# A change to a kernel

A Trainium2 kernel in raw Bass. Each change is traced through the code before it is run; then its result is given, and at the end why.

## The inputs

From the reference program:

~~~python
kernel_name = 'mk_early_fusion_d1_tok_img1024_r4_8d2848'
~~~

The reference program's inputs, by name, type and shape:

~~~text
x: float32 [16, 3, 96, 96]
txt: float32 [16, 128, 256]
L0_tok_W: float32 [768, 256]
L0_tok_b: float32 [256]
L0_tok_cls_token: float32 [1, 1, 256]
L0_attn_W_qkv: float32 [768, 256]
L0_attn_W_o: float32 [256, 256]
L0_ffn_router_w: float32 [256, 8]
L0_ffn_w1: float32 [8, 256, 1024]
L0_ffn_b1: float32 [8, 1024]
L0_ffn_w2: float32 [8, 1024, 256]
L0_ffn_b2: float32 [8, 256]
L0_ffn_gamma: float32 [8, 256]
L0_ffn_beta: float32 [8, 256]
~~~

## The kernel

This version passes the check below. Parts that the changes do not touch are left out, as marked.

~~~python
from contextlib import ExitStack
import numpy as np
import concourse.bass as bass
from concourse import mybir
F32 = mybir.dt.float32
F16 = mybir.dt.float16
BF16 = mybir.dt.bfloat16
I32 = mybir.dt.int32
U32 = mybir.dt.uint32
ALU = mybir.AluOpType
ACT = mybir.ActivationFunctionType
AX = mybir.AxisListType
P = 128
NB, CH, IMG, PATCH = 16, 3, 96, 16
# ... lines 15 to 17 left out
D = 256
KD = D // P
TXT = 128
S = 1 + NPATCH + TXT
SR = S + 1
TAIL = S - P
HEAD = 1 + NPATCH
NH, DK = 16, 16
PAIRS = NH // 2
E, FF = 8, 1024
KF = FF // P
N = NB * S
# ... lines 30 to 36 stand in the diff
LN1_EPS = 1e-5
MOE_EPS = 1e-6
MSCALE = 16.0
TAIL_UNITS = [(0, 3, 3), (6, 1, 1)]
ST_UNITS = [(0, 3), (3, 3), (6, 2)]
SLOT = 64
def wait_apart(eng, sem, value, stood):
    if not isinstance(value, int):
        value = eng.to_reg(value)
    eng.wait_ge(stood, 1)
    eng.wait_ge(sem, value)
# ... lines 48 to 50 left out
    def __call__(self, ins, alone=False):
# ... lines 52 to 57 left out
def stage_attention(nc, a, wts):
    W1H, W1L, W2H, W2L = wts
    with ExitStack() as ctx:
        sb = lambda n, s, d: ctx.enter_context(nc.sbuf_tensor(n, s, d))
        ps = lambda n, s, d=F32: ctx.enter_context(nc.psum_tensor(n, s, d))
        sem = lambda n: ctx.enter_context(nc.semaphore(n))
# ... lines 64 to 73 left out
        wq_h = sb("wq_h", [P, KD, 3 * D], F16)
        wq_l = sb("wq_l", [P, KD, 3 * D], F16)
        wo_h = sb("wo_h", [P, KD, D], F16)
        wo_l = sb("wo_l", [P, KD, D], F16)
        rw = sb("rw", [P, KD, E], F32)
        mhalf = sb("mhalf", [P, 2, 1], F32)
# ... lines 80 to 85 left out
        xh = sb("xh", [P, KD, 2 * P], F16)
        xl = sb("xl", [P, KD, 2 * P], F16)
# ... lines 88 to 93 left out
        QA = sb("QA", [P, 2, PAIRS, SR], F16)
# ... lines 95 to 101 left out
        PH = sb("PH", [P, 2, PAIRS, S], F16)
        PL = PT[:, :, :, :].rearrange("p a j t -> p (a j t)").bitcast(F16)\
# ... lines 104 to 109 left out
        ohl = sb("ohl", [P, 2, KD, 2 * P], F16)
        oh, ol = ohl[:, 0], ohl[:, 1]
        x2T = ohl[:, :, :, :].rearrange("p a k t -> p (a k t)").bitcast(F32).rearrange("p (k t) -> p k t", k=KD)
# ... lines 113 to 160 left out
        def await_(eng, name, value):
            if isinstance(value, int) and value <= 0:
                return
            eng.wait_ge(s[name], value)
# ... lines 165 to 177 left out
        def _(sp):
# ... lines 179 to 185 left out
            def load_rows(dst, b, landed):
                sp.dma_start(dst[0:1, 0, :], a["cls"].rearrange("a b d -> (a b) d")).then_inc(landed, 16)
                sp.dma_start(dst[1:HEAD, 0, :], a["pe_rows"][bass.ds(b * NPATCH, NPATCH), :]).then_inc(landed, 16)
                sp.dma_start(dst[HEAD:P, 0, :], txt[bass.ds(b * TXT, P - HEAD), :]).then_inc(landed, 16)
                sp.dma_start(dst[0:TAIL, 1, :], txt[bass.ds(b * TXT + P - HEAD, TAIL), :]).then_inc(landed, 16)
            def load_w1(b):
                sp.dma_start(stg[:, :].rearrange("p (a f) -> p a f", a=1),
                             a["w1"].rearrange("e (k p) f -> p (e k) f", p=P)[:, bass.ds(b, 1), :]).then_inc(s["wst"], 16)
            def load_w2(b):
                sp.dma_start(stg[:, :].rearrange("p (a f) -> p a f", a=4),
                             a["w2"].rearrange("e (k p) f -> p (e k) f", p=P)[:, bass.ds(b * 4, 4), :]).then_inc(s["wst"], 16)
            def move_maxima(b, par):
                sp.wait_ge(s["mt_ok"], 2 * b + 2)
                rows = QA[48:113:64, par]
                sp.dma_start(rows[:, :, 0:P], mT_m[:, :]).then_inc(s["mrow"], 16)
# ... lines 201 to 204 left out
            def store_h2(b):
                sp.wait_ge(s["h2_ok"], b + 1)
                sp.dma_start(a["out"][bass.ds(b * S, P), :], HR[:, 0, :]).then_inc(s["h2_out"], 16)
                sp.dma_start(a["out"][bass.ds(b * S + P, TAIL), :], HR[0:TAIL, 1, :]).then_inc(s["h2_out"], 16)
# ... lines 209 to 215 left out
            def one(b, par):
                if there(b + 1):
                    await_(sp, "xn_ok", b + 1)
                    load_rows(H, b + 1, s["h_in"])
                if there(b) and there(b - 1):
                    await_(sp, "wlo", 2 * b)
# ... lines 222 to 224 left out
                if there(b - 2):
                    normed, stored = b - 2, 32 * (b - 2)
                    if not isinstance(b, int):
                        normed, stored = sp.to_reg(normed), sp.to_reg(stored)
                    await_(sp, "x2_ok", normed)
                    await_(sp, "h2_out", stored)
                    load_rows(HR, b - 2, s["hr_in"])
                if there(b):
                    await_(sp, "wlo", 2 * b + 1)
# ... lines 234 to 239 left out
        def _(pool):
# ... lines 241 to 255 left out
            def rsqrt(ve, rs, done, wanted, b):
                pool.wait_ge(s[wanted], b + 1)
                nc.gpsimd.tensor_tensor(rs[:, :, :], ve[:, :, :], mhalf[:, :, :], ALU.pow).then_inc(s[done], 1)
            def rope(b):
                pool.wait_ge(s["rt_ok"], 3 * b + 3)
                await_(pool, "hi_ok", 4 * b)
                nc.gpsimd.tensor_tensor(rt1[:, :, :], rt1[:, :, :], rt2[:, :, :], ALU.add).then_inc(s["rope_ok"], 1)
            def lows(b):
                pool.wait_ge(s["hi_ok"], 4 * b + 4)
                r = rt1[:, :, :].rearrange("p a (q h d) -> p a q h d", q=2, h=NH)
                for q, slot in ((0, 2), (1, 1)):
                    nc.gpsimd.tensor_tensor(blk[:, :, q, :, slot * DK:(slot + 1) * DK], r[:, :, q],
                                            blk[:, :, q, :, 0:DK], ALU.subtract).then_inc(s["lo_ok"], 1)
# ... lines 269 to 280 left out
            def weights_low(b):
                pool.wait_ge(s["ph_ok"], 3 * b + 2)
                nc.gpsimd.tensor_tensor(PL[:, 1], PT[:, 1], PH[:, 1], ALU.subtract).then_inc(s["pl_odd_ok"], 1)
                pool.wait_ge(s["ph_ok"], 3 * b + 3)
                nc.gpsimd.tensor_tensor(PLt[0:TAIL], PTt[0:TAIL], PHt[0:TAIL], ALU.subtract).then_inc(s["pl_odd_ok"], 1)
            def gates(b):
                pool.wait_ge(s["ed_ok"], b + 1)
                await_(pool, "scattered", 64 * b)
                nc.gpsimd.tensor_tensor(e1[:, :, :], ed[:, :, :], consts[:, 0:1].rearrange("p (o a) -> p o a", o=1).to_broadcast([P, 2, 1]),
                                        ALU.add).then_inc(s["gate_step"], 1)
                pool.wait_ge(s["gate_step"], 4 * b + 1)
                nc.gpsimd.tensor_tensor(XR[:, :, 0, D:D + 1], e1[:, :, :],
                                        consts[:, 1:2].rearrange("p (o a) -> p o a", o=1).to_broadcast([P, 2, 1]),
                                        ALU.pow).then_inc(s["gate_step"], 1)
                pool.wait_ge(s["gate_step"], 4 * b + 2)
                nc.gpsimd.tensor_tensor(XR[:, :, 1, D:D + 1], XR[:, :, 0, D:D + 1], ed[:, :, :], ALU.mult).then_inc(s["gate_step"], 1)
                step = consts[:, 2:3].rearrange("p (o a) -> p o a", o=1).to_broadcast([P, 2, 2])
                nc.gpsimd.tensor_tensor(dest[:, :, :], dest[:, :, :], step, ALU.add).then_inc(s["gate_step"], 1)
                pool.wait_ge(s["gate_step"], 4 * b + 4)
                nc.gpsimd.tensor_tensor(XR[:, :, :, D + 1:D + 2].rearrange("p a c o -> p a (c o)"), dest[:, :, :],
                                        consts[:, 3:4].rearrange("p (o a) -> p o a", o=1).to_broadcast([P, 2, 2]), ALU.add).then_inc(s["row_ok"], 1)
# ... lines 302 to 331 left out
        def _(act):
            act.dma_start(pw, a["tok_w"].rearrange("(k p) d -> p k d", p=P)).then_inc(s["tokw_in"], 16)
            act.dma_start(pb, a["tok_b"].rearrange("(a d) -> a d", a=1).to_broadcast([P, D])).then_inc(s["tokb_in"], 16)
# ... lines 335 to 337 left out
            nc.scalar.activation(wq_h[:, :, :], wq32, ACT.Copy, scale=WSCALE).then_inc(s["wcv"], 1)
            nc.scalar.activation(wo_h[:, :, :], wo32, ACT.Copy, scale=WSCALE).then_inc(s["wcv"], 1)
            act.wait_ge(s["cleared"], 1)
            act.wait_ge(s["wcv"], 4)
            def x_high(b):
                act.wait_ge(s["xT_ps"], b + 1)
                nc.scalar.activation(xh[:, :, :], A6[:, :].rearrange("p (k t) -> p k t", k=KD), ACT.Copy).then_inc(s["xh_ok"], 1)
            def v_copy(b, par):
                act.wait_ge(s["v_ps"], b + 1)
                await_(act, "pv_ps", b - 1)
                nc.scalar.activation(VH[:, par, :, :, 0:DK], A6[:, :].rearrange("p (a h d) -> p a h d", a=2, h=NH),
                                     ACT.Copy, scale=VSCALE / WSCALE).then_inc(s["v_ok"], 1)
            def highs(b):
                act.wait_ge(s["rope_ok"], b + 1)
                await_(act, "qa_ps", 4 * b)
                r = rt1[:, :, :].rearrange("p a (q h d) -> p a q h d", q=2, h=NH)
                for q, slot in ((0, 0), (1, 0), (0, 1), (1, 2)):
                    nc.scalar.activation(blk[:, :, q, :, slot * DK:(slot + 1) * DK], r[:, :, q], ACT.Copy).then_inc(s["hi_ok"], 1)
            def qa_evac(b, par, q):
                for u in range(2):
                    act.wait_ge(s["qa_ps"], 4 * b + 2 * q + u + 1)
                    await_(act, "st_ps", 8 * (b - 1))
                    src = AQ[:, u, :].bitcast(F16)[:, 0:4 * SR].rearrange("p (j t) -> p j t", j=4)[:, :, 0:S]
                    nc.scalar.activation((QA, KA)[q][:, par, 4 * u:4 * u + 4, 0:S], src, ACT.Copy).then_inc(s["qa_ev"], 1)
            def exps(b):
                await_(act, "pv_ps", b)
# ... lines 364 to 377 left out
            def weights_high(b):
                for odd in range(2):
                    act.wait_ge(s["sel_ok"], 7 * b + 5 + odd)
                    nc.scalar.activation(PH[:, odd], PT[:, odd], ACT.Copy).then_inc(s["ph_ok"], 1)
                act.wait_ge(s["sel_ok"], 7 * b + 7)
                nc.scalar.activation(PHt[0:TAIL], PTt[0:TAIL], ACT.Copy).then_inc(s["ph_ok"], 1)
            def w_high(b, which):
                act.wait_ge(s["wst"], 32 * b + 16 * which + 16)
                n, high = ((1, W1H), (4, W2H))[which]
                nc.scalar.activation(high[:, bass.ds(b * n, n), :], stg[:, :].rearrange("p (a f) -> p a f", a=n),
                                     ACT.Copy, scale=WSCALE).then_inc(s["whi"], 1)
            def o_high(b):
                act.wait_ge(s["ot_ps"], b + 1)
                nc.scalar.activation(oh, A7[:, :].rearrange("p (k t) -> p k t", k=KD), ACT.Copy).then_inc(s["oh_ok"], 1)
            def x2_turned(b):
                act.wait_ge(s["x2t_ps"], b + 1)
                nc.scalar.activation(x2T, A7[:, :].rearrange("p (k t) -> p k t", k=KD), ACT.Copy).then_inc(s["x2t_ok"], 1)
            def x2_copy(b):
                act.wait_ge(s["x2_ok"], b + 1)
                nc.scalar.activation(XR[:, :, 1, 0:D], XR[:, :, 0, 0:D], ACT.Copy).then_inc(s["x2b_ok"], 1)
            def logits_copy(b):
                act.wait_ge(s["lg_ps"], b + 1)
                nc.scalar.activation(lg[:, :, :], A7[:, 0:2 * E].rearrange("p (a e) -> p a e", a=2), ACT.Copy).then_inc(s["lgc_ok"], 1)
# ... lines 401 to 431 left out
        def _(dve):
            dve.wait_ge(s["wcv"], 2)
            nc.vector.scalar_tensor_tensor(out=wq_l[:, :, :], in0=wq32, scalar=WSCALE, in1=wq_h[:, :, :],
                                           op0=ALU.mult, op1=ALU.subtract).then_inc(s["wcv"], 1)
            nc.vector.scalar_tensor_tensor(out=wo_l[:, :, :], in0=wo32, scalar=WSCALE, in1=wo_h[:, :, :],
                                           op0=ALU.mult, op1=ALU.subtract).then_inc(s["wcv"], 1)
            dve.wait_ge(s["tokb_in"], 16)
            for t, (r0, n) in enumerate(tok_tiles):
                dve.wait_ge(s["emb_mm"], t + 1)
                nc.vector.tensor_tensor(emb[0:n, t, :], acc[t][0:n, :], pb[0:n, :], ALU.add).then_inc(s["emb_ok"], 1)
# ... lines 442 to 461 left out
            def norm1_apply(b):
                await_(dve, "rope_ok", b)
                dve.wait_ge(s["rs1_ok"], b + 1)
                normed(H, mv1, rs1, xn).then_inc(s["xn_ok"], 1)
            def x_low(b):
                dve.wait_ge(s["xh_ok"], b + 1)
                nc.vector.tensor_tensor(xl[:, :, :], A6[:, :].rearrange("p (k t) -> p k t", k=KD), xh[:, :, :],
                                        ALU.subtract).then_inc(s["xl_ok"], 1)
            def rotate(b):
                dve.wait_ge(s["qk_ps"], 2 * b + 2)
                await_(dve, "lo_ok", 2 * b)
# ... lines 473 to 478 left out
                nc.vector.tensor_tensor(rt1[:, :, :].rearrange("p a (h n) -> p a h n", n=DK),
                                        AQ[:, :, :].rearrange("p a (h n) -> p a h n", n=DK), cs, ALU.mult).then_inc(s["rt_ok"], 1)
                for even in range(2):
                    nc.vector.tensor_tensor(heads(rt2[:, :, :])[:, :, :, :, even], heads(AQ[:, :, :])[:, :, :, :, 1 - even],
                                            table(sinT, even), ALU.mult).then_inc(s["rt_ok"], 1)
            def maxima(b):
                u = 0
                for r in range(2):
                    for odd in range(2):
                        u += 1
                        dve.wait_ge(s["s_ps"], 8 * b + u)
                        nc.vector.tensor_reduce(mx_m[:, odd, 4 * r:4 * r + 4],
                                                AS[odd][:, :].rearrange("p (j t) -> p j t", j=4), AX.X, ALU.max).then_inc(s["s_max"], 1)
                for c0, (a0, n, gap) in zip((0, 6), TAIL_UNITS):
                    for odd in range(2):
                        u += 1
                        dve.wait_ge(s["s_ps"], 8 * b + u)
                        nc.vector.tensor_reduce(mx_t[:, c0 + odd * n:c0 + odd * n + n],
                                                AS[odd][:, 0:n * S].rearrange("p (j t) -> p j t", j=n), AX.X, ALU.max).then_inc(s["s_max"], 1)
            def weights_low(b):
                dve.wait_ge(s["ph_ok"], 3 * b + 1)
                nc.vector.tensor_tensor(PL[:, 0], PT[:, 0], PH[:, 0], ALU.subtract).then_inc(s["pl_ok"], 1)
            def v_low(b, par):
                dve.wait_ge(s["v_ok"], b + 1)
                nc.vector.scalar_tensor_tensor(out=VL[:, par, :, :, 0:DK], in0=A6[:, :].rearrange("p (a h d) -> p a h d", a=2, h=NH),
                                               scalar=VSCALE / WSCALE, in1=VH[:, par, :, :, 0:DK],
                                               op0=ALU.mult, op1=ALU.subtract).then_inc(s["vl_ok"], 1)
            def maxima_turned(b):
                dve.wait_ge(s["mt_ps"], b + 1)
                nc.vector.tensor_scalar(mT_m[:, :], AS[0][0:2 * PAIRS, 0:P], -1.0 / MSCALE, None, ALU.mult).then_inc(s["mt_ok"], 1)
                nc.vector.tensor_scalar(mT_t[:, :], AS[0][0:8, P:2 * P], -1.0 / MSCALE, None, ALU.mult).then_inc(s["mt_ok"], 1)
            def w_low(b, which):
                dve.wait_ge(s["whi"], 2 * b + which + 1)
                n, high, low = ((1, W1H, W1L), (4, W2H, W2L))[which]
                nc.vector.scalar_tensor_tensor(out=low[:, bass.ds(b * n, n), :], in0=stg[:, :].rearrange("p (a f) -> p a f", a=n),
                                               scalar=WSCALE, in1=high[:, bass.ds(b * n, n), :],
                                               op0=ALU.mult, op1=ALU.subtract).then_inc(s["wlo"], 1)
            RS = 11
            def o_norm(b):
                dve.wait_ge(s["pv_ps"], b + 1)
                await_(dve, "ot_ps", b)
# ... lines 520 to 523 left out
                for half, n in ((0, P), (1, TAIL)):
                    nc.vector.tensor_tensor(On[0:n, half, :].rearrange("p (h d) -> p h d", h=NH), sums[half][0:n, :, 0:DK],
                                            rec[0:n, half, :].rearrange("p (h a) -> p h a", a=1).to_broadcast([n, NH, DK]),
                                            ALU.mult).then_inc(s["on_ok"], 1)
            def o_low(b):
                dve.wait_ge(s["oh_ok"], b + 1)
                nc.vector.tensor_tensor(ol, A7[:, :].rearrange("p (k t) -> p k t", k=KD), oh,
                                        ALU.subtract).then_inc(s["ol_ok"], 1)
            def residual(b, link):
                dve.wait_ge(s["pj_ps"], b + 1)
                dve.wait_ge(s["hr_in"], 64 * b + 64)
                nc.vector.scalar_tensor_tensor(out=HR[:, :, :], in0=A7[:, :].rearrange("p (a t) -> p a t", a=2),
                                               scalar=1.0 / WSCALE, in1=HR[:, :, :], op0=ALU.mult, op1=ALU.add).then_inc(s["h2_ok"], 1)
                dve.wait_ge(s["h2_ok"], b + 1)
                stats(link, HR, st2, mv2, ve2).then_inc(s["ve2_ok"], 1)
            def norm2_apply(b):
                await_(dve, "scattered", 64 * b)
                dve.wait_ge(s["rs2_ok"], b + 1)
                normed(HR, mv2, rs2, XR[:, :, 0, 0:D]).then_inc(s["x2_ok"], 1)
            def choose(b, link):
# ... lines 544 to 550 left out
                nc.vector.tensor_tensor(df[:, :, :], m8[:, :, 1:2], m8[:, :, 0:1], ALU.subtract).then_inc(s["df_ok"], 1)
# ... lines 552 to 610 left out
        def _(pe):
            mm = nc.tensor.matmul
# ... lines 613 to 632 left out
            def x_turn(b):
                pe.wait_ge(s["xn_ok"], b + 1)
                await_(pe, "vl_ok", b)
                turn(A6, xn, "xT_ps")
            def project_qk(b, half):
                if half == 0:
                    pe.wait_ge(s["xl_ok"], b + 1)
                    await_(pe, "qa_ev", 4 * b)
# ... lines 641 to 665 left out
            def wait_bank(b, u):
                await_(pe, "s_max", 8 * b + (u - 2))
            def scores(b, par):
                pe.wait_ge(s["qa_ev"], 4 * b + 4)
                await_(pe, "mt_ok", 2 * b)
                u = 0
                for r in range(2):
                    for odd in range(2):
# ... lines 674 to 678 left out
                        rows = slice(64 * odd, 64 * odd + 64)
# ... lines 680 to 683 left out
                for a0, n, gap in TAIL_UNITS:
                    for odd in range(2):
# ... lines 686 to 690 left out
                        rows = slice(64 * odd, 64 * odd + 64)
# ... lines 692 to 701 left out
            def scores_turned(b, par, units):
                for u in units:
                    odd = u % 2
                    rows = slice(64 * odd, 64 * odd + 64)
                    if u >= 2:
                        wait_apart(pe, s["exp_ok"], 8 * b + u - 1, s["cleared"])
                    elif u == 0:
                        await_(pe, "on_ok", 4 * b)
# ... lines 710 to 720 left out
            def values(b, par):
                w = DK + 1
                pe.wait_ge(s["vl_ok"], b + 1)
                for odd in range(2):
                    pe.wait_ge(*((s["pl_ok"], b + 1), (s["pl_odd_ok"], 2 * b + 1))[odd])
                    for h in range(odd, NH, 2):
                        wh, wl = PH[:, odd, h // 2, 0:P], PL[:, odd, h // 2, 0:P]
                        out = AT[0][:, h * w:(h + 1) * w]
                        mm(out, wh, VH[:, par, 0, h, :], start=True, stop=False, skip_group_check=True)
                        mm(out, wh, VL[:, par, 0, h, :], start=False, stop=False, skip_group_check=True)
                        mm(out, wl, VH[:, par, 0, h, :], start=False, stop=True, skip_group_check=True)
            def values_tail(b, par):
                w = DK + 1
                pe.wait_ge(s["pl_odd_ok"], 2 * b + 2)
                for h in range(NH):
                    odd, j = h % 2, h // 2
                    out = AT[1][0:TAIL, h * w:(h + 1) * w]
                    for n, wh, wl, half in ((P, PH[:, odd, j, P:S], PL[:, odd, j, P:S], 0),
                                            (TAIL, PHt[0:TAIL, odd, j, :], PLt[0:TAIL, odd, j, :], 1)):
                        mm(out, wh, VH[0:n, par, half, h, :], start=(half == 0), stop=False, skip_group_check=True)
                        mm(out, wh, VL[0:n, par, half, h, :], start=False, stop=False, skip_group_check=True)
                        ins = mm(out, wl, VH[0:n, par, half, h, :], start=False, stop=(half == 1), skip_group_check=True)
                ins.then_inc(s["pv_ps"], 1)
            def o_turn(b):
                pe.wait_ge(s["on_ok"], 4 * b + 4)
                await_(pe, "slot_ok", b)
                turn(A7, On, "ot_ps")
            def project(b):
                pe.wait_ge(s["ol_ok"], b + 1)
                for half in range(2):
                    for k in range(KD):
                        t = slice(half * P, half * P + P)
                        ins = three(A7[:, half * D:(half + 1) * D], oh[:, k, t], ol[:, k, t], wo_h[:, k, :], wo_l[:, k, :],
                                    k == 0, k == KD - 1)
# ... lines 755 to 758 left out
            def logits(b):
                pe.wait_ge(s["x2t_ok"], b + 1)
                for half in range(2):
                    for k in range(KD):
                        ins = mm(A7[:, half * E:(half + 1) * E], x2T[:, k, half * P:(half + 1) * P], rw[:, k, :],
                                 start=(k == 0), stop=(k == KD - 1))
                ins.then_inc(s["lg_ps"], 1)
            def ranks(b):
                pe.wait_ge(s["cnt_ok"], b + 1)
                for half in range(2):
                    out = A7[:, 32 + half * E:32 + (half + 1) * E]
                    mm(out, upper[:, :], cnt[:, half, :], start=True, stop=False)
                    ins = mm(out, ones_b[:, 0:1].to_broadcast([P, P]), runb[:, half, :], start=False, stop=True)
# ... lines 772 to 811 left out
RING = 4
FB = 2
def stage_experts(nc, a, wts):
    W1H, W1L, W2H, W2L = wts
    with ExitStack() as ctx:
        sb = lambda n, s, d: ctx.enter_context(nc.sbuf_tensor(n, s, d))
        sem = lambda n: ctx.enter_context(nc.semaphore(n))
        ident = sb("ident2", [P, P], F32)
        ones = sb("ones2", [P, P], F32)
        gam = sb("gam", [P, E, D], F32)
        bet = sb("bet", [P, E, D], F32)
# ... lines 823 to 836 stand in the diff
        ends = sb("ends", [1, E], I32)
        X = sb("X", [P, RING, 2, XROW], F32)
        gd = sb("gd", [P, RING, 2, 2], F32)
        xh = sb("xh2", [P, 2, KD, TR], F16)
        xl = sb("xl2", [P, 2, KD, TR], F16)
        hf = sb("hf", [P, KF, TR], F32)
        hh = sb("hh", [P, 2, KF, TR], F16)
        hl = sb("hl", [P, 2, KF, TR], F16)
        xb = sb("xb", [P, 2, 2, D], F32)
        r = sb("r", [P, 2, D], F32)
        st = sb("st", [P, 2, 6], F32)
        mv = sb("mv", [P, 2, 2], F32)
        rs = sb("rs", [P, 2, 1], F32)
        rg = sb("rg", [P, 2, 1], F32)
# ... lines 851 to 856 stand in the diff
        HP = [ctx.enter_context(nc.psum_tensor(f"HP{i}", [P, FB, TR], F32)) for i in range(KF // FB)]
        OP = [ctx.enter_context(nc.psum_tensor(f"OP{i}", [P, 2, D], F32)) for i in range(2)]
        names = ("ve_ok rs_ok half_ok c_in params_in ends_ok tab tot_ps pad_ok pads xt_ps xh_ok xl_ok gd_ok h_ps h_ok hh_ok hl_ok o_ps xb_ok r_ok "
                 "setup_step norm_step2 nrm_ok scaled_ok y_ok y_out").split()
        s = {n: sem(n) for n in names}
        x_in = [sem(f"x_in_{i}") for i in range(RING)]
        block = ctx.enter_context(nc.Block())
# ... lines 864 to 870 stand in the diff
            for t in range(fours * RING, TILES + 3):
# ... lines 872 to 877 stand in the diff
            eng.wait_ge(sem_, value)
        def expert_of(eng, t):
            return eng.value_load(table[0:1, bass.ds(t, 1)], min_val=0, max_val=E - 1)
        def x_arrived(eng, t, c):
            eng.wait_ge(x_in[c], 16 * (t // RING + 1) if isinstance(t, int) else (t + (RING - c)) * (16 // RING))
        def two_halves(rows):
            return rows.rearrange("(h p) c -> p h c", p=P)
        pads = pad[:, :].rearrange("p (h c) -> p h c", h=2)
        def store_pads(eng, experts):
            for e in experts:
                z = eng.value_load(ends[0:1, e:e + 1], min_val=0, max_val=E * REG - TR)
                eng.dma_start(two_halves(a["slots"][bass.ds(z, TR), :]), pads).then_inc(s["pads"], 16)
        @block.sync
        def _(sp):
            for dst, n in ((tc_, "tile_c"), (ident, "ident"), (b1s, "b1_t"), (pad, "pad")):
                sp.dma_start(dst[:, :], a[n]).then_inc(s["c_in"], 16)
            sp.wait_ge(s["c_in"], 16 * 4)
            sp.dma_start(two_halves(a["slots"][E * REG:E * REG + TR, :]), pads).then_inc(s["pads"], 16)
            sp.wait_ge(s["ends_ok"], 1)
            store_pads(sp, range(E // 2))
            sp.wait_ge(s["tab"], 1)
            sp.wait_ge(s["pads"], 16 * (E + 1))
            def load(t, c):
                row = sp.value_load(table[0:1, bass.ds(t + TILES, 1)], min_val=0, max_val=E * REG)
                free = t - (RING - 1)
                if not isinstance(t, int):
                    free = sp.to_reg(free)
# ... lines 905 to 911 stand in the diff
            rounds(sp, one)
        @block.tensor
        def _(pe):
            mm = nc.tensor.matmul
            pe.wait_ge(s["pad_ok"], 1)
            mm(XT[0][:, 0, 0:E], ones[:, :], a["total"][:, :], start=True, stop=True).then_inc(s["tot_ps"], 1)
            pe.wait_ge(s["c_in"], 16 * 4)
            pe.wait_ge(s["tab"], 1)
            def turn(t, c):
# ... lines 921 to 931 stand in the diff
                    for f in range(FB):
                        for k in range(KD):
# ... lines 934 to 948 stand in the diff
                            pe.wait_ge(s["hl_ok"], (KF // FB) * t + f // FB + 1)
                        wh = W2H[:, :, :].rearrange("p a f -> p (a f)")[:, bass.ds(e * (KF * D) + f * D, D)]
                        wl = W2L[:, :, :].rearrange("p a f -> p (a f)")[:, bass.ds(e * (KF * D) + f * D, D)]
                        mm(OP[par][:, half, :], hh[:, par, f, rows], wh, start=(f == 0), stop=False)
                        mm(OP[par][:, half, :], hh[:, par, f, rows], wl, start=False, stop=False)
                        ins = mm(OP[par][:, half, :], hl[:, par, f, rows], wh, start=False, stop=(f == KF - 1))
                ins.then_inc(s["o_ps"], 1)
            turn(0, 0)
            expert = {}
            def one(t, c):
                before = (c - 1) % RING
# ... lines 960 to 963 left out
                if there(t) and there(t + 1):
                    turn(t + 1, (c + 1) % RING)
# ... lines 966 to 970 left out
        @block.scalar
        def _(act):
            act.wait_ge(s["c_in"], 16 * 4)
            act.wait_ge(s["ends_ok"], 1)
            store_pads(act, range(E // 2, E))
            for dst, n in ((b2s, "b2"), (gam, "gamma"), (bet, "beta")):
                act.dma_start(dst[:, :, :].rearrange("p e d -> p (e d)"),
                              a[n].rearrange("(o e) d -> o (e d)", o=1).to_broadcast([P, E * D])).then_inc(s["params_in"], 16)
            act.wait_ge(s["tab"], 1)
# ... lines 980 to 992 stand in the diff
                if bank == 0:
# ... lines 994 to 1000 stand in the diff
                    x_high(t + 1, (c + 1) % RING)
                if there(t):
                    e = expert_of(act, t)
                    for bank in range(KF // FB):
                        gelu(t, c, bank, e)
                        gelu_high(t, c, bank)
            rounds(act, one)
        @block.vector
        def _(dve):
            link = Chain(dve, s["setup_step"], 0)
            nc.vector.memset(ones[:, :], 1.0).then_inc(s["pad_ok"], 1)
# ... lines 1012 to 1037 stand in the diff
            link(ins)
            link(nc.vector.tensor_scalar(tf[:, 2, :], tf[:, 2, :], -float(E * REG), float(E * REG), ALU.mult, ALU.add))
            link(nc.vector.tensor_tensor(tf[:, 1, :], tf[:, 1, :], tf[:, 2, :], ALU.add))
            nc.vector.tensor_copy(table[:, :], tf[:, 0:2, :].rearrange("o a t -> o (a t)")).then_inc(s["tab"], 1)
# ... lines 1042 to 1085 stand in the diff
                ins.then_inc(s["y_ok"], 1)
            dve.wait_ge(s["params_in"], 16 * 3)
            x_low(0, 0)
            def one(t, c):
                link = Chain(dve, s["norm_step2"], (t - 2) * CH, s["tab"])
                c2 = (c - 2) % RING
                if there(t) and there(t + 1):
                    x_low(t + 1, (c + 1) % RING)
                if there(t - 2):
                    residual(t - 2, c2, link)
                if there(t):
                    gelu_low(t, c, (0, 1))
                if there(t - 2):
                    normed(t - 2, c2, link)
                if there(t):
                    gelu_low(t, c, (2, 3))
                if there(t - 2):
                    shifted(t - 2, c2)
            rounds(dve, one)
        @block.gpsimd
        def _(pool):
            nc.gpsimd.memset(mhalf[:, :, :], -0.5).then_inc(s["half_ok"], 1)
# ... lines 1108 to 1136 stand in the diff
                if there(t - 2):
                    rsqrt(t - 2)
                if there(t - 3):
                    scatter(t - 3, (c - 3) % RING)
# ... lines 1141 to 1147 stand in the diff
        with ExitStack() as w:
            sb = lambda n, s: w.enter_context(nc.sbuf_tensor(n, s, F16))
            wts = (sb("W1H", [P, E * KD, FF]), sb("W1L", [P, E * KD, FF]),
                   sb("W2H", [P, E * KF, D]), sb("W2L", [P, E * KF, D]))
            stage_attention(nc, a, wts)
            stage_experts(nc, a, wts)
def constants():
    def bf16_bits(v):
        return (np.ascontiguousarray(v, dtype=np.float32).view(np.uint32) >> 16).astype(np.uint16)
    c = {}
    c["ident"] = np.eye(P, dtype=np.float32)
    c["ident_h"] = np.eye(P, dtype=np.float16)
    c["ident_b"] = bf16_bits(np.eye(P))
    q = np.arange(P)
    m = np.where(q[None, :] > q[:, None], np.float32(NEG), np.float32(0))
    c["mask_m"] = bf16_bits(m)
    mt = np.zeros((P, S), np.float32)
# ... lines 1165 to 1168 left out
    inv = (np.float32(10000.0) ** (np.arange(0, DK, 2, dtype=np.float32) / np.float32(DK))).astype(np.float32)
    ang = (np.arange(S, dtype=np.float32)[:, None] / inv[None, :]).astype(np.float32)
    cos, sin = np.cos(ang).astype(np.float32), np.sin(ang).astype(np.float32)
    ct = np.zeros((P, 2, DK // 2, 2), np.float32)
    st = np.zeros_like(ct)
    for half, n in ((0, P), (1, TAIL)):
# ... lines 1175 to 1178 left out
    c["cosT"] = (ct / np.float32(WSCALE)).reshape(P, 2, DK)
    c["sinT"] = (st / np.float32(WSCALE)).reshape(P, 2, DK)
    c["upper"] = bf16_bits(np.triu(np.ones((P, P), np.float32), 1))
    c["ones_b"] = bf16_bits(np.ones((P, 2)))
    r = np.zeros((P, 24), np.float32)
    r[:, 0:E] = np.arange(E)
    r[:, 8:16] = np.arange(E) * REG
    r[TAIL:, 17] = 100.0
    for half in range(2):
        for k in range(2):
            r[:, 18 + 2 * half + k] = half * P + q - S
    c["route_c"] = r
    pad = np.zeros((P, 2, XROW), np.float32)
# ... lines 1192 to 1200 stand in the diff
    import numpy as _np
    import concourse.bacc as _bacc
    from concourse import mybir as _mybir
    from concourse.bass_utils import run_bass_kernel_spmd as _run
    g = {k: _np.asarray(v) for k, v in inputs.items()}
    x = g["x"].reshape(NB, CH, GRID, PATCH, GRID, PATCH)
    arrays = {
        "patch_t": x.transpose(1, 3, 5, 0, 2, 4).reshape(CH * PATCH * PATCH, NB * NPATCH),
        "txt": g["txt"], "tok_w": g["L0_tok_W"], "tok_b": g["L0_tok_b"], "cls": g["L0_tok_cls_token"],
        "wqkv_t": g["L0_attn_W_qkv"].T, "wo_t": g["L0_attn_W_o"].T, "router": g["L0_ffn_router_w"],
        "w1": g["L0_ffn_w1"], "w2": g["L0_ffn_w2"], "b2": g["L0_ffn_b2"],
        "b1_t": g["L0_ffn_b1"].reshape(E, KF, P).transpose(2, 0, 1).reshape(P, E * KF),
# ... lines 1213 to 1218 left out
    a["out"] = nc.dram_tensor("out_0", (N + TR, D), _mybir.dt.float32, kind="ExternalOutput").ap()
    a["pe_rows"] = nc.dram_tensor("pe_rows", (NB * NPATCH, D), _mybir.dt.float32).ap()
    a["slots"] = nc.dram_tensor("slots", (E * REG + TR, XROW), _mybir.dt.float32).ap()
    build(nc, a)
    r = _run(nc, [{"in_" + n: v for n, v in arrays.items()}], core_ids=[0])
    return r.results[0]["out_0"][:N].reshape(NB, S, D)
~~~

## The check

Each version is built for the chip and then run in the instruction-level simulator with its race detector on. The run must end, and the outputs must be finite and agree with the reference within bounds. A version can fail by a data race, a semaphore race, a deadlock, NaN or inf, wrong values, a read of memory that it has not written, or a refusal by the build. The simulator fills memory that was never written with NaN and refuses most reads of bytes that still belong to an earlier tile.

## Change 1, to the kernel above

~~~diff
--- before.py
+++ after.py
@@ -30,7 +30,10 @@
 TR = 2 * P
 REG = N + TR
 XROW = D + 2
-TILES = (2 * N + E * (TR - 1)) // TR
+UNITS = (2 * N + E * (P - 1)) // P
+NS = E + 1
+NP = (UNITS - E) // 2
+TILES = NP + NS
 WSCALE = 64.0
 VSCALE = 8.0
 NEG = -1.0e30
@@ -823,14 +826,13 @@
         b2s = sb("b2s", [P, E, D], F32)
         b1s = sb("b1s", [P, E * KF], F32)
         pad = sb("pad", [P, 2 * XROW], F32)
-        tc_ = sb("tc_", [1, TILES * E + E], F32)
+        tc_ = sb("tc_", [1, TILES * E + E + TILES], F32)
         ctot = sb("ctot", [P, E], F32)
-        ni = sb("ni", [1, 2, E], I32)
-        ntf = sb("ntf", [1, E], F32)
-        cum = sb("cum", [1, 4, 2 * E], F32)
-        gap = sb("gap", [1, E], F32)
-        ge = sb("ge", [1, TILES, E], F32)
-        gp = sb("gp", [1, TILES, E], F32)
+        ni = sb("ni", [1, 3, E], I32)
+        ntf = sb("ntf", [1, 2, E], F32)
+        cum = sb("cum", [1, 2, 4, 2 * E], F32)
+        took = sb("took", [1, 3, 2 * E], F32)
+        gap = sb("gap", [1, 2, E], F32)
         tf = sb("tf", [1, 3, TILES], F32)
         zf = sb("zf", [1, E], F32)
         table = sb("table", [1, 2 * TILES], I32)
@@ -851,6 +853,7 @@
         ve = sb("ve", [P, 2, 1], F32)
         mhalf = sb("mhalf2", [P, 2, 1], F32)
         nrm = sb("nrm", [P, 2, D], F32)
+        ge, gp = [nrm[0:1, i, 0:TILES * E].rearrange("o (t e) -> o t e", e=E) for i in range(2)]
         y = sb("y", [P, 2, 2, D], F32)
         du = sb("du", [P, 2, 2, 1], U32)
         XT = [ctx.enter_context(nc.psum_tensor(f"XT{i}", [P, KD, TR], F32)) for i in range(2)]
@@ -864,7 +867,7 @@
         def rounds(eng, one):
             for t in range(RING):
                 one(t, t)
-            fours = (TILES - 1) // RING
+            fours = (NP - 1) // RING
             with eng.Fori(1, fours) as g:
                 for c in range(RING):
                     one(g * RING + c, c)
@@ -872,6 +875,10 @@
                 one(t, t % RING)
         def there(t):
             return not isinstance(t, int) or 0 <= t < TILES
+        def halves(t):
+            return 2 if not isinstance(t, int) or t < NP else 1
+        def stored(t):
+            return 32 * t if not isinstance(t, int) or t <= NP else 16 * (t + NP)
         def await_(eng, sem_, value):
             if isinstance(value, int) and value <= 0:
                 return
@@ -905,7 +912,8 @@
                 await_(sp, s["xt_ps"], free)
                 await_(sp, s["gd_ok"], free)
                 await_(sp, s["xb_ok"], free)
-                sp.dma_start(X[:, c], two_halves(a["slots"][bass.ds(row, TR), :])).then_inc(x_in[c], 16)
+                nh = halves(t)
+                sp.dma_start(X[:, c, 0:nh], two_halves(a["slots"][bass.ds(row, nh * P), :])).then_inc(x_in[c], 16)
             def one(t, c):
                 if there(t):
                     load(t, c)
@@ -921,11 +929,11 @@
                 x_arrived(pe, t, c)
                 await_(pe, s["xl_ok"], t - 1)
                 for k in range(KD):
-                    for half in range(2):
+                    for half in range(halves(t)):
                         ins = nc.tensor.transpose(XT[c % 2][:, k, half * P:(half + 1) * P], X[:, c, half, k * P:(k + 1) * P], ident[:, :])
                 ins.then_inc(s["xt_ps"], 1)
             def up(t, c, e):
-                par = c % 2
+                par, n = c % 2, halves(t) * P
                 pe.wait_ge(s["xl_ok"], t + 1)
                 for bank in range(KF // FB):
                     await_(pe, s["h_ok"], (t - 1) * (KF // FB) + bank + 1)
@@ -934,15 +942,15 @@
                             off = k * FF + (bank * FB + f) * P
                             wh = W1H[:, :, :].rearrange("p a f -> p (a f)")[:, bass.ds(e * (KD * FF) + off, P)]
                             wl = W1L[:, :, :].rearrange("p a f -> p (a f)")[:, bass.ds(e * (KD * FF) + off, P)]
-                            out = HP[bank][:, f, :]
-                            mm(out, wh, xh[:, par, k, :], start=(k == 0), stop=False)
-                            mm(out, wh, xl[:, par, k, :], start=False, stop=False)
-                            ins = mm(out, wl, xh[:, par, k, :], start=False, stop=(k == KD - 1))
+                            out = HP[bank][:, f, 0:n]
+                            mm(out, wh, xh[:, par, k, 0:n], start=(k == 0), stop=False)
+                            mm(out, wh, xl[:, par, k, 0:n], start=False, stop=False)
+                            ins = mm(out, wl, xh[:, par, k, 0:n], start=False, stop=(k == KD - 1))
                     ins.then_inc(s["h_ps"], 1)
             def down(t, c, e):
                 par = c % 2
                 await_(pe, s["r_ok"], t - 1)
-                for half in range(2):
+                for half in range(halves(t)):
                     rows = slice(half * P, (half + 1) * P)
                     for f in range(KF):
                         if half == 0 and f % FB == 0:
@@ -980,13 +988,14 @@
             def x_high(t, c):
                 act.wait_ge(s["xt_ps"], t + 1)
                 await_(act, s["h_ps"], (KF // FB) * (t - 1))
-                nc.scalar.activation(xh[:, c % 2], XT[c % 2][:, :, :], ACT.Copy).then_inc(s["xh_ok"], 1)
+                n = halves(t) * P
+                nc.scalar.activation(xh[:, c % 2, :, 0:n], XT[c % 2][:, :, 0:n], ACT.Copy).then_inc(s["xh_ok"], 1)
             def gelu(t, c, bank, e):
-                n = (KF // FB) * t + bank + 1
+                n, w = (KF // FB) * t + bank + 1, halves(t) * P
                 act.wait_ge(s["h_ps"], n)
                 await_(act, s["hl_ok"], n - KF // FB)
                 for f in range(FB):
-                    ins = nc.scalar.activation(hf[:, bank * FB + f, :], HP[bank][:, f, :], ACT.Gelu,
+                    ins = nc.scalar.activation(hf[:, bank * FB + f, 0:w], HP[bank][:, f, 0:w], ACT.Gelu,
                                                bias=b1s[:, bass.ds(e * KF + (bank * FB + f), 1)], scale=1.0 / WSCALE)
                 ins.then_inc(s["h_ok"], 1)
             def gelu_high(t, c, bank):
@@ -994,7 +1003,8 @@
                     await_(act, s["o_ps"], t - 1)
                 act.wait_ge(s["h_ok"], (KF // FB) * t + bank + 1)
                 f = slice(FB * bank, FB * bank + FB)
-                nc.scalar.activation(hh[:, c % 2, f, :], hf[:, f, :], ACT.Copy).then_inc(s["hh_ok"], 1)
+                w = halves(t) * P
+                nc.scalar.activation(hh[:, c % 2, f, 0:w], hf[:, f, 0:w], ACT.Copy).then_inc(s["hh_ok"], 1)
             x_high(0, 0)
             def one(t, c):
                 if there(t) and there(t + 1):
@@ -1012,26 +1022,48 @@
             dve.wait_ge(s["c_in"], 16 * 4)
             dve.wait_ge(s["tot_ps"], 1)
             link(nc.vector.tensor_copy(ctot[:, :], XT[0][:, 0, 0:E]))
-            link(nc.vector.tensor_tensor(zf[:, :], ctot[0:1, :], tc_[:, TILES * E:], ALU.add))
+            link(nc.vector.tensor_tensor(zf[:, :], ctot[0:1, :], tc_[:, TILES * E:TILES * E + E], ALU.add))
             nc.vector.tensor_copy(ends[:, :], zf[:, :]).then_inc(s["ends_ok"], 1)
-            link(nc.vector.tensor_scalar(ntf[:, :], ctot[0:1, :], float(TR - 1), None, ALU.add))
-            link(nc.vector.tensor_copy(ni[:, 0, :], ntf[:, :]))
-            link(nc.vector.tensor_single_scalar(ni[:, 1, :], ni[:, 0, :], TR.bit_length() - 1, ALU.arith_shift_right))
-            link(nc.vector.tensor_copy(ntf[:, :], ni[:, 1, :]))
-            link(nc.vector.memset(cum[:, :, 0:E], 0.0))
-            link(nc.vector.tensor_copy(cum[:, 0, E:2 * E], ntf[:, :]))
-            for i, d in enumerate((1, 2, 4)):
-                link(nc.vector.tensor_tensor(cum[:, i + 1, E:2 * E], cum[:, i, E:2 * E], cum[:, i, E - d:2 * E - d], ALU.add))
-            link(nc.vector.tensor_scalar(gap[:, :], ntf[:, :], -float(TR), float(REG), ALU.mult, ALU.add))
+            link(nc.vector.tensor_scalar(zf[:, :], ctot[0:1, :], float(P - 1), None, ALU.add))
+            link(nc.vector.tensor_copy(ni[:, 0, :], zf[:, :]))
+            for i, shift in ((1, P.bit_length() - 1), (2, P.bit_length())):
+                ins = nc.vector.tensor_single_scalar(ni[:, i, :], ni[:, 0, :], shift, ALU.arith_shift_right)
+            link(ins)
+            link(nc.vector.tensor_copy(ntf[:, :, :], ni[:, 1:3, :]))
+            def running(group, counts):
+                link(nc.vector.tensor_copy(cum[:, group, 0, E:2 * E], counts))
+                for i, d in enumerate((1, 2, 4)):
+                    link(nc.vector.tensor_tensor(cum[:, group, i + 1, E:2 * E], cum[:, group, i, E:2 * E],
+                                                 cum[:, group, i, E - d:2 * E - d], ALU.add))
+                return cum[:, group, 3, :]
+            link(nc.vector.memset(cum[:, :, :, 0:E], 0.0))
+            pairs = running(0, ntf[:, 1, :])
+            nc.vector.memset(took[:, 1, E:2 * E], 0.0)
+            link(nc.vector.tensor_single_scalar(took[:, 0, :], pairs, float(NP), ALU.min))
+            link(nc.vector.tensor_tensor(took[:, 1, 0:E], took[:, 0, E:2 * E], took[:, 0, E - 1:2 * E - 1], ALU.subtract))
+            link(nc.vector.scalar_tensor_tensor(out=took[:, 2, 0:E], in0=took[:, 1, 0:E], scalar=-2.0, in1=ntf[:, 0, :],
+                                                op0=ALU.mult, op1=ALU.add))
+            singles = running(1, took[:, 2, 0:E])
+            nc.vector.tensor_scalar(gap[:, 0, :], took[:, 1, 0:E], -float(TR), float(REG), ALU.mult, ALU.add)
+            link(nc.vector.tensor_scalar(gap[:, 1, :], took[:, 2, 0:E], -float(P), float(REG), ALU.mult, ALU.add))
+            link(nc.vector.tensor_tensor(zf[:, :], took[:, 1, 1:E + 1], took[:, 1, 0:E], ALU.subtract))
+            link(nc.vector.scalar_tensor_tensor(out=gap[:, 1, :], in0=zf[:, :], scalar=float(TR), in1=gap[:, 1, :],
+                                                op0=ALU.mult, op1=ALU.add))
             tn = tc_[:, 0:TILES * E].rearrange("o (t e) -> o t e", e=E)
-            link(nc.vector.tensor_tensor(ge[:, :, :], tn, cum[:, 3, E:2 * E].rearrange("o (a e) -> o a e", a=1).to_broadcast([1, TILES, E]),
-                                         ALU.is_ge))
-            link(nc.vector.tensor_tensor(gp[:, :, :], ge[:, :, :],
-                                         gap[:, :].rearrange("o (a e) -> o a e", a=1).to_broadcast([1, TILES, E]), ALU.mult))
+            groups = ((slice(0, NP), NP, took[:, 0, E:2 * E], 0), (slice(NP, TILES), NS, singles[:, E:2 * E], 1))
+            for rows, n, bound, g in groups:
+                ins = nc.vector.tensor_tensor(ge[:, rows, :], tn[:, rows, :],
+                                              bound.rearrange("o (a e) -> o a e", a=1).to_broadcast([1, n, E]), ALU.is_ge)
+            link(ins)
+            for rows, n, bound, g in groups:
+                ins = nc.vector.tensor_tensor(gp[:, rows, :], ge[:, rows, :],
+                                              gap[:, g, :].rearrange("o (a e) -> o a e", a=1).to_broadcast([1, n, E]), ALU.mult)
+            link(ins)
             link(nc.vector.tensor_reduce(tf[:, 0, :], ge[:, :, :], AX.X, ALU.add))
             link(nc.vector.tensor_reduce(tf[:, 1, :], gp[:, :, :], AX.X, ALU.add))
-            link(nc.vector.scalar_tensor_tensor(out=tf[:, 1, :], in0=tn[:, :, 0], scalar=float(TR), in1=tf[:, 1, :],
-                                                op0=ALU.mult, op1=ALU.add))
+            link(nc.vector.tensor_tensor(tf[:, 1, :], tf[:, 1, :], tc_[:, TILES * E + E:], ALU.add))
+            link(nc.vector.scalar_tensor_tensor(out=tf[:, 1, NP:TILES], in0=took[:, 1, 0:1].to_broadcast([1, NS]), scalar=float(TR),
+                                                in1=tf[:, 1, NP:TILES], op0=ALU.mult, op1=ALU.add))
             link(nc.vector.tensor_scalar(tf[:, 2, :], tf[:, 0, :], float(E) - 0.5, None, ALU.is_lt))
             for j in range(2):
                 ins = nc.vector.tensor_tensor(tf[:, j, :], tf[:, j, :], tf[:, 2, :], ALU.mult)
@@ -1042,44 +1074,49 @@
             dve.wait_ge(s["tab"], 1)
             def x_low(t, c):
                 dve.wait_ge(s["xh_ok"], t + 1)
-                nc.vector.tensor_tensor(xl[:, c % 2], XT[c % 2][:, :, :], xh[:, c % 2],
+                nh = halves(t)
+                n = nh * P
+                nc.vector.tensor_tensor(xl[:, c % 2, :, 0:n], XT[c % 2][:, :, 0:n], xh[:, c % 2, :, 0:n],
                                         ALU.subtract).then_inc(s["xl_ok"], 1)
                 x_arrived(dve, t, c)
                 await_(dve, s["y_ok"], t - (RING - 1))
-                nc.vector.tensor_copy(gd[:, c], X[:, c, :, D:D + 2]).then_inc(s["gd_ok"], 1)
+                nc.vector.tensor_copy(gd[:, c, 0:nh], X[:, c, 0:nh, D:D + 2]).then_inc(s["gd_ok"], 1)
             def gelu_low(t, c, banks):
                 for bank in banks:
                     f = slice(FB * bank, FB * bank + FB)
                     dve.wait_ge(s["hh_ok"], (KF // FB) * t + bank + 1)
-                    nc.vector.tensor_tensor(hl[:, c % 2, f, :], hf[:, f, :], hh[:, c % 2, f, :], ALU.subtract).then_inc(s["hl_ok"], 1)
+                    w = halves(t) * P
+                    nc.vector.tensor_tensor(hl[:, c % 2, f, 0:w], hf[:, f, 0:w], hh[:, c % 2, f, 0:w], ALU.subtract).then_inc(s["hl_ok"], 1)
             CH = 3
             def residual(t, c, link):
                 dve.wait_ge(s["o_ps"], t + 1)
                 dve.wait_ge(s["xb_ok"], t + 1)
-                nc.vector.scalar_tensor_tensor(out=r[:, :, :], in0=OP[c % 2][:, :, :], scalar=1.0 / WSCALE, in1=xb[:, c % 2],
-                                               op0=ALU.mult, op1=ALU.add).then_inc(s["r_ok"], 1)
+                nh = halves(t)
+                nc.vector.scalar_tensor_tensor(out=r[:, 0:nh, :], in0=OP[c % 2][:, 0:nh, :], scalar=1.0 / WSCALE,
+                                               in1=xb[:, c % 2, 0:nh], op0=ALU.mult, op1=ALU.add).then_inc(s["r_ok"], 1)
                 dve.wait_ge(s["r_ok"], t + 1)
-                for half in range(2):
+                for half in range(nh):
                     ins = nc.vector.bn_stats(st[:, half, :], r[:, half, :])
                 link(ins, alone=True)
-                for half in range(2):
+                for half in range(nh):
                     ins = nc.vector.bn_aggr(mv[:, half, :], st[:, half, :])
                 link(ins)
-                nc.vector.tensor_scalar(ve[:, :, :], mv[:, :, 1:2], MOE_EPS, None, ALU.add).then_inc(s["ve_ok"], 1)
+                nc.vector.tensor_scalar(ve[:, 0:nh, :], mv[:, 0:nh, 1:2], MOE_EPS, None, ALU.add).then_inc(s["ve_ok"], 1)
             def normed(t, c, link):
                 dve.wait_ge(s["rs_ok"], t + 1)
-                link(nc.vector.tensor_tensor(rg[:, :, :], rs[:, :, :], gd[:, c, :, 0:1], ALU.mult))
+                nh = halves(t)
+                link(nc.vector.tensor_tensor(rg[:, 0:nh, :], rs[:, 0:nh, :], gd[:, c, 0:nh, 0:1], ALU.mult))
                 await_(dve, s["y_ok"], t)
-                for half in range(2):
+                for half in range(nh):
                     ins = nc.vector.tensor_scalar(nrm[:, half, :], r[:, half, :], mv[:, half, 0:1], rg[:, half, :],
                                                   ALU.subtract, ALU.mult)
                 ins.then_inc(s["nrm_ok"], 1)
-                await_(dve, s["y_out"], 32 * (t - 1))
-                nc.vector.tensor_copy(du[:, c % 2], gd[:, c, :, 1:2])
+                await_(dve, s["y_out"], stored(t - 1))
+                nc.vector.tensor_copy(du[:, c % 2, 0:nh], gd[:, c, 0:nh, 1:2])
             def shifted(t, c):
                 e = expert_of(dve, t)
                 dve.wait_ge(s["scaled_ok"], t + 1)
-                for half in range(2):
+                for half in range(halves(t)):
                     ins = nc.vector.scalar_tensor_tensor(out=y[:, c % 2, half, :],
                                                          in0=bet[:, :, :].rearrange("p e d -> p (e d)")[:, bass.ds(e * D, D)],
                                                          scalar=gd[:, c, half, 0:1], in1=nrm[:, half, :], op0=ALU.mult, op1=ALU.add)
@@ -1108,29 +1145,32 @@
             pool.wait_ge(s["half_ok"], 1)
             pool.wait_ge(s["tab"], 1)
             pool.wait_ge(s["params_in"], 16 * 3)
-            def of_expert(table_, e):
+            def of_expert(table_, e, nh):
                 row = table_[:, :, :].rearrange("p e d -> p (e d)")[:, bass.ds(e * D, D)]
-                return row.rearrange("p (h d) -> p h d", h=1).to_broadcast([P, 2, D])
+                return row.rearrange("p (h d) -> p h d", h=1).to_broadcast([P, nh, D])
             def biased(t, c):
                 e = expert_of(pool, t)
                 x_arrived(pool, t, c)
                 await_(pool, s["r_ok"], t - 1)
-                nc.gpsimd.tensor_tensor(xb[:, c % 2], X[:, c, :, 0:D], of_expert(b2s, e), ALU.add).then_inc(s["xb_ok"], 1)
+                nh = halves(t)
+                nc.gpsimd.tensor_tensor(xb[:, c % 2, 0:nh], X[:, c, 0:nh, 0:D], of_expert(b2s, e, nh), ALU.add).then_inc(s["xb_ok"], 1)
             def rsqrt(t):
                 pool.wait_ge(s["ve_ok"], t + 1)
-                nc.gpsimd.tensor_tensor(rs[:, :, :], ve[:, :, :], mhalf[:, :, :], ALU.pow).then_inc(s["rs_ok"], 1)
+                nh = halves(t)
+                nc.gpsimd.tensor_tensor(rs[:, 0:nh, :], ve[:, 0:nh, :], mhalf[:, 0:nh, :], ALU.pow).then_inc(s["rs_ok"], 1)
             def scatter(t, c):
                 if not isinstance(t, int) or t:
-                    wait_apart(pool, s["y_out"], 32 * t, s["tab"])
+                    wait_apart(pool, s["y_out"], stored(t), s["tab"])
                 wait_apart(pool, s["y_ok"], t + 1, s["tab"])
-                for half in range(2):
+                for half in range(halves(t)):
                     nc.gpsimd.indirect_dma_start(
                         out=a["out"], out_offset=bass.IndirectOffsetOnAxis(ap=du[:, c % 2, half, :], axis=0),
                         in_=y[:, c % 2, half, :], in_offset=None, compute_op=ALU.add).then_inc(s["y_out"], 16)
             def scaled(t):
                 e = expert_of(pool, t)
                 pool.wait_ge(s["nrm_ok"], t + 1)
-                nc.gpsimd.tensor_tensor(nrm[:, :, :], nrm[:, :, :], of_expert(gam, e), ALU.mult).then_inc(s["scaled_ok"], 1)
+                nh = halves(t)
+                nc.gpsimd.tensor_tensor(nrm[:, 0:nh, :], nrm[:, 0:nh, :], of_expert(gam, e, nh), ALU.mult).then_inc(s["scaled_ok"], 1)
             def one(t, c):
                 if there(t):
                     biased(t, c)
@@ -1141,7 +1181,7 @@
                 if there(t - 2):
                     scaled(t - 2)
             rounds(pool, one)
-            pool.wait_ge(s["y_out"], 32 * TILES)
+            pool.wait_ge(s["y_out"], stored(TILES))
 def build(nc, a):
     with ExitStack() as ctx:
         a["total"] = ctx.enter_context(nc.sbuf_tensor("total", [P, E], F32))
@@ -1192,9 +1232,11 @@
     for half in range(2):
         pad[:, half, D + 1] = N + half * P + q
     c["pad"] = pad.reshape(P, 2 * XROW)
-    t = np.zeros((1, TILES * E + E), np.float32)
-    t[0, :TILES * E] = np.repeat(np.arange(TILES), E)
-    t[0, TILES * E:] = np.arange(E) * REG
+    t = np.zeros((1, TILES * E + E + TILES), np.float32)
+    which = np.concatenate([np.arange(NP), np.arange(NS)])
+    t[0, :TILES * E] = np.repeat(which, E)
+    t[0, TILES * E:TILES * E + E] = np.arange(E) * REG
+    t[0, TILES * E + E:] = which * np.repeat([TR, P], [NP, NS])
     c["tile_c"] = t
     return c
 def kernel(**inputs):
~~~

### Trace

1. The diff, hunk by hunk.
 - Constants: `UNITS`, `NS`, `NP`, and `TILES = NP + NS`.
 - SBUF of stage 2: `tc_` longer; `ni`, `ntf`, `cum`, `gap` gain a group; `took` is new; `ge`, `gp` become views of `nrm`.
 - `rounds`: the loop length comes from `NP`. `halves(t)` and `stored(t)` are new.
 - SP `load`: `nh` halves per tile.
 - PE `turn`, `up`, `down`: widths `halves(t) * P`, over XT, HP and OP.
 - ACT `x_high`, `gelu`, `gelu_high`: narrower widths.
 - DVE setup: a new table of experts and rows. DVE tile steps: widths, and the `y_out` wait.
 - Pool: widths, the `y_out` waits and the final wait.
 - Host: `tile_c` gets per-group indices and offsets.

2. Sizes. NPATCH = 36 from a 6 by 6 grid, so S = 165 and N = 2640. The old TILES was (5280 + 2040)//256 = 28. Now UNITS = (5280 + 1016)//128 = 49, NS = 9, NP = 41//2 = 20, TILES = 29. Is coverage complete for every routing? Let u_e = ceil(n_e/128), whose sum is at most 49. With 20 or more whole pairs, the singles are U - 40, at most 9. With fewer than 20 pairs, each expert leaves at most one single, so at most 8. Both fit NS = 9.

3. Does `(n + 127) >> 8` give floor(u/2)? `ni[:, 1]` shifts by `P.bit_length() - 1` = 7 and `ni[:, 2]` by 8, both from `ni[:, 0]`. For n = 300: 427 >> 7 = 3 and 427 >> 8 = 1, as wanted. `ntf` receives both after `link(ins)`.

4. Group 0. `running(0, ntf[:, 1, :])` gives prefix sums, with zeros in columns 0 to 7 from the linked memset of `cum`. `took[:, 0]` clips them at 20. `took[:, 1, 0:E]` subtracts columns 7..14 from columns 8..15, the pairs taken per expert. `took[:, 1, 8]` is read later by `took[:, 1, 1:E + 1]`. Who writes it? The memset of `took[:, 1, E:2 * E]`, issued before a linked instruction on the same in-order queue. Written before the read.

5. Row of a single with index i and expert e. The sum of `gap[:, 1]` over e' < e is e*REG - 128*(singles before) + 256*(took_e - took_0). Adding i*128 from the last columns of `tc_` and `took_0 * TR` gives e*REG + 256*took_e + 128*(i - singles before). That is the row directly after the pairs of e. For pairs, `gap[:, 0]` gives e*REG + 256*(i - pairs before). Surplus tiles have a `ge` sum of 8, so `tf[:, 2]` = 0; they get expert 0 and row E*REG, which is the initialised pad region. Correct.

6. Do the tiles read unwritten slots? An expert's last single covers 128 rows up to a multiple of 128 at or above n_e. `store_pads` writes 256 rows from n_e, at most 127 of which a single reads. The pad destinations within one 128-row scatter are consecutive residues, hence unique. A surplus pair tile loads exactly TR rows of the final region. Closed.

7. `ge` and `gp` lie in `nrm[0:1, i, 0:232]`, with 256 columns available. Their last readers are the two linked `tensor_reduce` calls. `nrm` is next written in `normed(0)`, later on the DVE after further links. Pool touches `nrm` only after `nrm_ok`. The alias is ordered.

8. Space. The removed `ge` and `gp` took 1792 bytes per partition. The additions are 148 + 32 + 32 + 256 + 192 + 32 = 692. Space falls.

9. `rounds`. Formerly fours = 6, with the tail from 24, so `Fori(1, fours)` ends exclusively. Now fours = 19//4 = 4. The prologue is t = 0..3, the loop 4..15, the tail 16..31 = TILES + 2. Symbolic tiles reach t + 1 = 16 in the loop, all below 20, so `halves` = 2 is right for them. Every single tile has an integer t.

10. Semaphores for singles. Tile 20 loads `X[:, 0, 0:1]` with one DMA, still +16 on `x_in[0]`; `x_arrived` wants 16*(20//4 + 1) = 96, and tiles 0, 4, .., 20 give 96. `h_ps`, `h_ok`, `hh_ok` and `hl_ok` still rise by four per tile, `norm_step2` by three, and the other compute counts by one. In `down`, the `hl_ok` waits sit in half 0, which remains. No count is lost.

11. `y_out`. stored(20) = 640 and stored(21) = 16*41 = 656, that is 640 + 16. The final stored(29) = 16*49 = 784 = 20*32 + 9*16. Before writing `du[:, c % 2]` for tile t, DVE waits stored(t - 1), which covers scatters 0..t-2, the last users of that slot. At t = 21 this is 640: scatters 0..19. Scatter t itself waits stored(t), so no two tiles' accumulates overlap. These values match.

12. Widths. For tile 20, the transposes write `XT[0][:, k, 0:128]`; `x_high` and `x_low` read 0:128. `up` writes `HP[bank][:, f, 0:128]`, and gelu reads 0:128. `down` writes `OP[0][:, 0]`; `residual` reads `0:nh`. `mv`, `ve`, `rs`, `rg`, `gd` and `xb` are all cut at `nh`. No reader is wider than its writer. The start flags still open each group, and the groups of one bank run one after another.

13. Operand legality. Pool operands `nrm`, `X`, `b2s`, `rs` and `ve` are all SBUF. `took[:, 1, 0:1].to_broadcast([1, NS])` is [1, 9], like `tf[:, 1, NP:TILES]`. PSUM inputs remain one per DVE instruction.

14. `zf` is reused. `nc.vector.tensor_copy(ends[:, :], zf[:, :]).then_inc(s["ends_ok"], 1)` is not linked, and the next instruction writes `zf` through `tensor_scalar(zf[:, :], ctot[0:1, :], float(P - 1), ...)`. Is this write after read on one engine a race? Both are DVE instructions. The Trainium skill's VectorE page says that the next op does not start until the pipe empties, and warns that this does not make a read after a write safe. The hazard here is the opposite one: the copy has consumed its eight inputs before the later instruction produces output. An instruction that is not held may start earlier, but the queue is strict FIFO. The code does hold self-waits such as `await_(dve, s["y_ok"], t - (RING - 1))` before `gd` is rewritten, which could mean that the checker wants such waits. The body of `Chain` is left out. This stays as the open risk.

15. Other same-engine reuses in the setup: the second rewrite of `zf`, for the difference of `took`, follows the linked `ni` copy. `gap[:, 1]` is updated in place after a link, and `tf[:, 1]` likewise. The paired `ge` instructions write disjoint rows, and the link on the second covers the first through in-order completion. They close.

16. Weighing. Table arithmetic, loop split, counts, widths and space all hold. The riskiest new access is the rewrite of `zf` directly behind the `ends` copy, closed by the in-order DVE stream where the earlier op only reads. If it were refused, it would be as a data race. The forecast is a pass, with that reservation.

Verdict before the run: it passes the check (chance of passing: 66 in 100).

### Result

The version failed with a data race.

~~~text
RaceCondition: Single-core race (core 0)
WRITE(zf) without proper synchronization with prior op READ(zf) which is DVE instruction #924, but this WRITE is only synchronized with DVE instructions through #923.
Prior Instruction I-12790 : DVE TensorCopy wait:S[setup_step]>=2 out=[dt.int32@ends_set:[[8, 1], [1, 8]]] in=[dt.float32@zf_set:[[8, 1], [1, 8]]]  update:S[ends_ok]++1
Current Instruction I-12791 : DVE TensorScalarPtr out=[dt.float32@zf_set:[[8, 1], [1, 8]]] in=[dt.float32@ctot_set:[[8, 1], [1, 8]], 127] op0=AluOpType.add reverse0=False op1=AluOpType.bypass reverse1=False apply_transpose=False is_tensor_scalar_addr=False is_scalar_tensor_tensor=False is_tensor_tensor_scan=False negate_second_output=False  update:S[setup_step]++1
~~~

## Trying a fix

Step 14 found it: I-12790, the `ends` copy (DVE #924), reads `zf`; I-12791 writes `zf` while synchronized only through #923. In-order issue supplies no completion. A wait on the copy's own `ends_ok` supplies it; the other printed rewrites of setup buffers follow links.

~~~diff
--- before.py
+++ after.py
@@ -1025,4 +1025,5 @@
             link(nc.vector.tensor_tensor(zf[:, :], ctot[0:1, :], tc_[:, TILES * E:TILES * E + E], ALU.add))
             nc.vector.tensor_copy(ends[:, :], zf[:, :]).then_inc(s["ends_ok"], 1)
+            dve.wait_ge(s["ends_ok"], 1)
             link(nc.vector.tensor_scalar(zf[:, :], ctot[0:1, :], float(P - 1), None, ALU.add))
             link(nc.vector.tensor_copy(ni[:, 0, :], zf[:, :]))
~~~

The DVE now waits for the copy's completion before it rewrites `zf`, which also covers the later rewrite for the `took` difference. `ends_ok` rises once and every waiter wants 1, so no count shifts and no cycle forms. No space is added. The remaining risk is a fault the first stop hid: the new table arithmetic, the `nrm` alias or the single-half tail. Their recount shows none, though `Chain` is not fully printed. Chance of passing: 85 in 100.

The patched version passed the check.

The run confirms that a completed `ends` copy ahead of the first `zf` rewrite satisfies the race detector, and that no hidden fault stops this check; the patched version was not run on a chip. The added wait cures the fault with just the missing order. A separate buffer for the new intermediate would also mend it.

## Why change 1 failed

The rule that decides fits the message: under this check, a DVE compute instruction that overwrites bytes which an earlier DVE compute instruction reads, and which it does not read itself, needs a wait or an explicit drain covering that reader. In the kernel before the change, the instruction after the copy wrote `ntf`, and no printed line rewrote `zf`.

Whether a chip would be harmed is unclear and not run. The VectorE page calls the DRAIN no visibility fence; the stale same-engine reads that it measures are reads after writes, the other order. With eight elements per instruction harm looks unlikely, but that is inferred.

The trace in hindsight. Step 14 found the exact pair and argued it away: "The hazard here is the opposite one: the copy has consumed its eight inputs before the later instruction produces output." It took engine order as enough for a write after a read, though the check runs a race detector. The printed code hinted at the checker's need: `await_(dve, s["y_ok"], t - (RING - 1))` makes DVE wait on its own increments before `gd` is rewritten after DVE reads. The step noticed this wait and left the risk open; step 16 then called it closed.

Step 6 says a single reads at most 127 pad rows; an expert's last pair can also end in pad rows, at most 127 there as well, so its result stands. Step 8's 692 bytes is 37 + 8 + 8 + 64 + 48 + 8 = 173 words for `tc_`, `ni`, `ntf`, `cum`, `took` and `gap`, but it leaves out `tf` and `table`, which grow with `TILES` by 3 and 2 words. The additions are 178 words, or 712 bytes, so its conclusion that space falls stands.

To carry over. When a change reuses a scratch buffer, check that waits before the new write cover every earlier reader of the bytes it overwrites, even one on the same Vector queue; a reader that increments a different semaphore from the chain's is easily missed.
